# A change to a kernel

A Trainium2 kernel in Tile for eight cores. Each change is traced through the code before it is run; then its result is given, and at the end why.

## The inputs

From the reference program:

~~~python
kernel_name = 'mk_flamingo_gated_d1_seqx_r4_a90fb8'
~~~

The reference program's inputs, by name, type and shape, before any split over the cores:

~~~text
x: bfloat16 [2, 1024, 256]
ctx_1024: bfloat16 [2, 77, 256]
g_xattn: bfloat16 [1]
g_ffn: bfloat16 [1]
L0_xattn_Wq: bfloat16 [256, 256]
L0_xattn_bq: bfloat16 [256]
L0_xattn_Wk: bfloat16 [256, 256]
L0_xattn_bk: bfloat16 [256]
L0_xattn_Wv: bfloat16 [256, 256]
L0_xattn_bv: bfloat16 [256]
L0_xattn_Wo: bfloat16 [256, 256]
L0_xattn_bo: bfloat16 [256]
L0_ffn_Wg: bfloat16 [256, 8]
L0_ffn_W1: bfloat16 [8, 256, 512]
L0_ffn_W2: bfloat16 [8, 256, 512]
L0_ffn_W3: bfloat16 [8, 512, 256]
~~~

## The kernel

This version passes the check below.

~~~python
import concourse.bass as bass
from concourse import dve_ops, mybir
from concourse.libnrt import PhysicalAddress, get_dma_mask_from_physical, logical_to_physical_core_id
from concourse.kernels.custom_comms.operand import DstId, remote_transfer
F32, F16, BF, I32 = mybir.dt.float32, mybir.dt.float16, mybir.dt.bfloat16, mybir.dt.int32
ACT = mybir.ActivationFunctionType
ALU = mybir.AluOpType
AX = mybir.AxisListType
PE, AC, DV, PL = mybir.EngineType.PE, mybir.EngineType.Activation, mybir.EngineType.DVE, mybir.EngineType.Pool
def input_shard_spec():
    return {
        "x": ("core_a", ("core_b", "hbm"), None),
        "ctx_1024": ("core_a", None, None),
    }
def phys(lg, parity):
    return logical_to_physical_core_id(lg, parity, trn_type="TRN2")
def kernel(tc, ins, outs):
    nc = tc.nc
    out = outs[0]
    x, ctx = ins["x"], ins["ctx_1024"]
    S, SP = 77, 80
    I = lambda n: ins["L0_" + n]
    mm = nc.tensor.matmul
    TK = [slice(0, 128), slice(128, 256)]
    ENG = {PE, AC, DV, PL}
    with (
        tc.sbuf_pool(name="sb", bufs=1) as sb,
        tc.sbuf_pool(name="wk", bufs=2) as wk,
        tc.psum_pool(name="pa", bufs=1) as psa,
    ):
        def T(shape, dt, name):
            return sb.tile(shape, dt, name=name)
        acc = psa.tile([128, 512], F32, name="acc")
        py2 = [psa.tile([128, 2, 256], F32, name=f"py{i}") for i in range(2)]
        x_sb, ctx_sb = T([128, 2, 256], BF, "x_sb"), T([S, 256], BF, "ctx_sb")
        Wk, Wv, Wq, Wo = (T([128, 2, 256], BF, n) for n in ("Wk_", "Wv_", "Wq_", "Wo_"))
        Wg = T([128, 2, 9], BF, "Wg_")
        bqk, bvo, gts = T([4, 128], BF, "bqk"), T([128, 2, 256], BF, "bvo"), T([128, 2], BF, "gts")
        W1, W2, W3 = T([128, 8, 2, 512], BF, "W1_"), T([128, 8, 2, 512], BF, "W2_"), T([128, 8, 4, 256], BF, "W3_")
        idh, tri, ones, wz = (T([128, 128], F16, n) for n in ("idh", "tri", "ones", "wz"))
        hm8, hm = T([128, 8], F16, "hm8"), T([128, 8, SP], F16, "hm")
        ioti, iotr = T([128, 256], I32, "ioti"), T([128, 256], F16, "iotr")
        iotpi, iotp = T([128, 4], I32, "iotpi"), T([128, 4], F32, "iotp")
        epsc, zero8 = T([128, 1], F32, "epsc"), T([128, 8], F32, "zero8")
        Va = T([S, 16, 17], F16, "Va")
        st, mv, rs = T([128, 4, 6], F32, "st"), T([128, 4, 2], F32, "mv"), T([128, 4], F32, "rs")
        xn, xnT, xTr = T([128, 2, 256], F16, "xn"), T([128, 2, 2, 128], F16, "xnT"), T([128, 2, 2, 128], BF, "xTr")
        qT, cT = T([128, 2, 2, 128], F16, "qT"), T([128, 2, S], F16, "cT")
        bqkT, kt, Kbd = T([128, 4], F32, "bqkT"), T([128, 2, SP], F16, "kt"), T([128, 2, 8, SP], F16, "Kbd")
        nm_, PT = T([128, 2, 16], BF, "nm_"), T([S, 2, 16, 128], F16, "PT")
        x1, yn, tg = T([128, 2, 256], F16, "x1"), T([128, 2, 256], F16, "yn"), T([128, 2], F32, "tg")
        WoT, boT = T([128, 2, 256], BF, "WoT"), T([128, 2, 128], BF, "boT")
        Phi, Plo, ncs, lgX = T([128, 2, 9], F16, "Phi"), T([128, 2, 9], F16, "Plo"), T([128, 8], F32, "ncs"), T([128, 2, 9], F32, "lgX")
        l9, lgt, top = T([128, 2, 9], F32, "l9"), T([128, 2, 8], F32, "lgt"), T([128, 2, 8], F32, "top")
        M, R1 = T([128, 2, 8], F16, "M"), T([128, 2, 8], F32, "R1")
        cnti, basei, cum = T([1, 8], I32, "cnti"), T([1, 8], I32, "basei"), T([128, 8], F32, "cum")
        G, gm, GA = T([128, 2, 8], F32, "G"), T([128, 2, 2], F32, "gm"), T([128, 2, 2], F16, "GA")
        m1, th, hit = T([128, 2, 8], F32, "m1"), T([128, 2], F32, "th"), T([128, 2], F32, "hit")
        wA, wAh = T([128, 2, 2], F32, "wA"), T([128, 2, 2], F16, "wAh")
        gsb, wsb = T([128, 2, 256], F16, "gsb"), T([128, 2, 256], F16, "wsb")
        ypk, ysb = T([128, 2, 768], BF, "ypk"), T([128, 4, 256], BF, "ysb")
        mine = T([128, 2, 256], BF, "mine")
        every = [T([128, 8, 256], BF, f"every{t}") for t in range(2)]
        kc = lambda w: w.rearrange("(c p) n -> p c n", p=128)
        def evac(eng, dst, src):
            if eng == "a":
                nc.scalar.activation(dst, src, ACT.Identity)
            else:
                nc.vector.tensor_copy(dst, src)
        with (
            tc.psum_pool(name="ps", bufs=5) as psp,
            tc.manual_schedule(engines=ENG),
        ):
            def bank():
                return psp.tile([128, 512], F32, tag="b", name="b")
            def dummies(n):
                for _ in range(n):
                    mm(acc[:, 0:128], lhsT=wz[:], rhs=wz[:], start=True, stop=True)
            nc.sync.dma_start(out=x_sb[:], in_=x[0].rearrange("(t p) d -> p t d", t=2))
            nc.scalar.dma_start(out=ctx_sb[:], in_=ctx[0])
            nc.scalar.preload_act_table_set("natural_log_exp_and_others")
            nc.sync.dma_start(out=Wk[:], in_=kc(I("xattn_Wk")[:, :]))
            nc.sync.dma_start(out=Wq[:], in_=kc(I("xattn_Wq")[:, :]))
            nc.gpsimd.dma_start(out=bqk[2:4, :], in_=I("xattn_bk")[:].rearrange("(c p) -> c p", p=128))
            nc.gpsimd.dma_start(out=bqk[0:2, :], in_=I("xattn_bq")[:].rearrange("(c p) -> c p", p=128))
            nc.sync.dma_start(out=Wo[:], in_=kc(I("xattn_Wo")[:, :]))
            nc.sync.dma_start(out=Wv[:], in_=kc(I("xattn_Wv")[:, :]))
            nc.sync.dma_start(out=Wg[:, :, 0:8], in_=kc(I("ffn_Wg")[:, :]))
            for e in range(8):
                nc.sync.dma_start(out=W1[:, e], in_=kc(I("ffn_W1")[e]))
                nc.sync.dma_start(out=W2[:, e], in_=kc(I("ffn_W2")[e]))
                nc.sync.dma_start(out=W3[:, e], in_=kc(I("ffn_W3")[e]))
            nc.vector.memset(wz[:], 0.0)
            nc.vector.memset(ones[:], 1.0)
            nc.vector.memset(hm8[:], 0.25)
            nc.vector.memset(epsc[:], 1e-5)
            nc.vector.memset(zero8[:], 0.0)
            nc.vector.memset(Wg[:, :, 8:9], 1.0 / 256)
            nc.vector.memset(Va[:], 1.0)
            for i in range(2):
                nc.vector.memset(py2[i][:], 0.0)
            nc.gpsimd.affine_select(out=idh[:], in_=ones[:], compare_op=ALU.is_equal, fill=0.0, base=0,
                                    pattern=[[-1, 128]], channel_multiplier=1)
            nc.gpsimd.affine_select(out=hm8[:], in_=hm8[:], compare_op=ALU.is_ge, fill=0.0, base=0,
                                    pattern=[[-16, 8]], channel_multiplier=1)
            nc.gpsimd.affine_select(out=hm8[:], in_=hm8[:], compare_op=ALU.is_ge, fill=0.0, base=15,
                                    pattern=[[16, 8]], channel_multiplier=-1)
            nc.gpsimd.dma_start(out=bvo[:, 1, :], in_=I("xattn_bo")[:].partition_broadcast(128))
            nc.gpsimd.dma_start(out=bvo[:, 0, :], in_=I("xattn_bv")[:].partition_broadcast(128))
            nc.gpsimd.dma_start(out=gts[:, 0:1], in_=ins["g_xattn"][:].partition_broadcast(128))
            nc.gpsimd.dma_start(out=gts[:, 1:2], in_=ins["g_ffn"][:].partition_broadcast(128))
            nc.gpsimd.affine_select(out=tri[:], in_=ones[:], compare_op=ALU.is_ge, fill=0.0, base=0,
                                    pattern=[[1, 128]], channel_multiplier=-1)
            nc.gpsimd.iota(ioti[:], pattern=[[1, 256]], base=1, channel_multiplier=0)
            nc.gpsimd.iota(iotpi[:], pattern=[[128, 4]], base=1, channel_multiplier=1)
            nc.gpsimd.tensor_copy(iotr[:], ioti[:])
            nc.gpsimd.tensor_copy(iotp[:], iotpi[:])
            nc.scalar.activation(hm[:], hm8[:].unsqueeze(2).to_broadcast([128, 8, SP]), ACT.Identity)
            dummies(18)
            def stats(i, src):
                nc.vector.bn_stats(st[:, i, :], src)
                nc.vector.bn_aggr(mv[:, i, :], st[:, i, :])
            def rstd(i):
                nc.scalar.activation(rs[:, i:i + 1], mv[:, i, 1:2], ACT.Ln, bias=epsc[:])
                nc.scalar.activation(rs[:, i:i + 1], rs[:, i:i + 1], ACT.Exp, scale=-0.5)
            def norm(i, src, dst):
                nc.vector.tensor_scalar(dst, src, mv[:, i, 0:1], rs[:, i:i + 1], ALU.subtract, ALU.mult)
            def transp(src):
                p = bank()
                for c in range(2):
                    mm(p[:, c * 128:(c + 1) * 128], lhsT=src[:, c * 128:(c + 1) * 128], rhs=idh[:], start=True, stop=True)
                return p
            def Q_mm(t):
                p = bank()
                for m in range(2):
                    for c in range(2):
                        mm(p[:, m * 128:(m + 1) * 128], lhsT=Wq[:, c, m * 128:(m + 1) * 128], rhs=xnT[:, t, c, :], start=c == 0, stop=c == 1)
                nc.scalar.activation(qT[:, t, 0, :], p[:, 0:128], ACT.Identity, bias=bqkT[:, 0:1])
                nc.vector.tensor_scalar(qT[:, t, 1, :], p[:, 128:256], bqkT[:, 1:2], None, ALU.add)
            def smax(t, g):
                p = bank()
                m, h0 = g // 2, (g % 2) * 4
                mm(p[:, 0:4 * S].rearrange("p (h k) -> p h k", k=S), lhsT=qT[:, t, m, :], rhs=Kbd[:, m, h0:h0 + 4, 0:S], start=True, stop=True)
                nc.vector.tensor_reduce(
                    nm_[:, t, 4 * g:4 * g + 4], p[:, 0:4 * S].rearrange("p (h k) -> p h k", k=S), AX.X, ALU.max, negate=True)
            def probs(t, g):
                p = bank()
                m, h0 = g // 2, (g % 2) * 4
                for j in range(4):
                    h = 4 * g + j
                    sl = slice(j * 128, (j + 1) * 128)
                    mm(p[:S, sl], lhsT=Kbd[:, m, h0 + j, 0:S], rhs=qT[:, t, m, :], start=True, stop=False)
                    mm(p[:S, sl], lhsT=nm_[:, t, h:h + 1].to_broadcast([128, S]), rhs=idh[:], start=False, stop=True)
                nc.scalar.activation(PT[:, t, 4 * g:4 * g + 4, :].rearrange("p h k -> p (h k)"), p[:S, :], ACT.Exp)
            def av_mm(t, g, av):
                for j in range(4):
                    h = 4 * g + j
                    mm(av[:, h * 17:(h + 1) * 17], lhsT=PT[:, t, h, :], rhs=Va[:, h, :], start=True, stop=True)
            def o_part(av):
                av3 = av[:, 0:272].rearrange("p (h d) -> p h d", d=17)
                rc = wk.tile([128, 16], F32, name="rc")
                nc.vector.reciprocal(rc[:], av3[:, :, 16])
                o = wk.tile([128, 256], F16, name="o")
                nc.vector.tensor_tensor(out=o[:].rearrange("p (h d) -> p h d", d=16), in0=av3[:, :, 0:16],
                                        in1=rc[:].unsqueeze(2).to_broadcast([128, 16, 16]), op=ALU.mult)
                return o
            def oT_part(o, eng):
                p = transp(o)
                oT = wk.tile([128, 256], F16, name="oT")
                evac(eng, oT[:], p[:, 0:256])
                return oT
            def logits_mm(oT):
                p = bank()
                for c in range(2):
                    mm(p[:, 0:9], lhsT=boT[:, c, :], rhs=Wg[:, c, :], start=c == 0, stop=False)
                for c in range(2):
                    for i, P in enumerate((Phi, Plo)):
                        mm(p[:, 0:9], lhsT=oT[:, c * 128:(c + 1) * 128], rhs=P[:, c, :], start=False, stop=c == 1 and i == 1)
                return p
            def top2(t, p):
                nc.vector.scalar_tensor_tensor(out=l9[:, t, :], in0=p[:, 0:9], scalar=tg[:, 0:1], in1=lgX[:, t, :], op0=ALU.mult, op1=ALU.add)
                nc.vector.scalar_tensor_tensor(out=lgt[:, t, :], in0=ncs[:], scalar=l9[:, t, 8:9], in1=l9[:, t, 0:8], op0=ALU.mult, op1=ALU.add)
                nc.vector.max(top[:, t, :], lgt[:, t, :])
                nc.vector.tensor_scalar(M[:, t, :], lgt[:, t, :], top[:, t, 1:2], None, ALU.is_ge)
            def x1_mm(oT):
                p = bank()
                mm(p[:, 0:256], lhsT=idh[:], rhs=bvo[:, 1, :], start=True, stop=False)
                for c in range(2):
                    mm(p[:, 0:256], lhsT=oT[:, c * 128:(c + 1) * 128], rhs=Wo[:, c, :], start=False, stop=c == 1)
                return p
            def x1_ev(t, p):
                nc.vector.scalar_tensor_tensor(out=x1[:, t, :], in0=p[:, 0:256], scalar=tg[:, 0:1], in1=x_sb[:, t, :],
                                               op0=ALU.mult, op1=ALU.add)
            stats(0, x_sb[:, 0, :])
            p = bank()
            for c in range(2):
                mm(p[:, c * S:(c + 1) * S], lhsT=ctx_sb[:, c * 128:(c + 1) * 128], rhs=idh[:S, :S], start=True, stop=True)
            nc.vector.tensor_copy(cT[:].rearrange("p c n -> p (c n)"), p[:, 0:2 * S])
            rstd(0)
            stats(1, x_sb[:, 1, :])
            rstd(1)
            norm(0, x_sb[:, 0, :], xn[:, 0, :])
            pxr = [transp(x_sb[:, t, :]) for t in range(2)]
            evac("a", xTr[:, 0].rearrange("p c n -> p (c n)"), pxr[0][:, 0:256])
            pk = bank()
            for m in range(2):
                for c in range(2):
                    mm(pk[:, m * S:(m + 1) * S], lhsT=Wk[:, c, m * 128:(m + 1) * 128], rhs=cT[:, c, :], start=c == 0, stop=c == 1)
            pb = bank()
            mm(pb[:, 0:4], lhsT=bqk[:], rhs=idh[:4, :4], start=True, stop=True)
            nc.vector.tensor_copy(bqkT[:], pb[:, 0:4])
            for m in range(2):
                nc.vector.tensor_scalar(kt[:, m, 0:S], pk[:, m * S:(m + 1) * S], bqkT[:, 2 + m:3 + m], None, ALU.add)
                nc.vector.tensor_tensor(
                    out=Kbd[:, m, :, 0:S],
                    in0=kt[:, m, 0:S].unsqueeze(1).to_broadcast([128, 8, S]),
                    in1=hm[:, :, 0:S], op=ALU.mult)
                if m == 0:
                    norm(1, x_sb[:, 1, :], xn[:, 1, :])
            p = transp(xn[:, 0, :])
            evac("a", xnT[:, 0].rearrange("p c n -> p (c n)"), p[:, 0:256])
            dummies(4)
            Q_mm(0)
            p = transp(xn[:, 1, :])
            evac("a", xnT[:, 1].rearrange("p c n -> p (c n)"), p[:, 0:256])
            evac("a", xTr[:, 1].rearrange("p c n -> p (c n)"), pxr[1][:, 0:256])
            pw = bank()
            for c in range(2):
                for a in range(2):
                    mm(pw[:, c * 256 + a * 128:c * 256 + (a + 1) * 128], lhsT=Wo[:, a, c * 128:(c + 1) * 128], rhs=idh[:], start=True, stop=True)
            smax(0, 0)
            smax(0, 1)
            Q_mm(1)
            evac("a", WoT[:].rearrange("p c n -> p (c n)"), pw[:])
            smax(0, 2)
            probs(0, 0)
            smax(0, 3)
            pv_ = bank()
            for c in range(2):
                mm(pv_[:S, 0:256], lhsT=cT[:, c, :], rhs=Wv[:, c, :], start=c == 0, stop=False)
            mm(pv_[:S, 0:256], lhsT=idh[:S, :S], rhs=bvo[:S, 0, :], start=False, stop=True)
            probs(0, 1)
            nc.scalar.activation(Va[:, :, 0:16], pv_[:S, 0:256].rearrange("p (h d) -> p h d", d=16), ACT.Identity)
            smax(1, 0)
            pr = bank()
            for a in range(2):
                for c in range(2):
                    mm(pr[:, a * 9:(a + 1) * 9], lhsT=WoT[:, c, a * 128:(a + 1) * 128], rhs=Wg[:, c, :], start=c == 0, stop=c == 1)
            for t in range(2):
                for c in range(2):
                    mm(pr[:, 18 + t * 9:27 + t * 9], lhsT=xTr[:, t, c, :], rhs=Wg[:, c, :], start=c == 0, stop=c == 1)
            for c in range(2):
                mm(pr[:, 36:45], lhsT=ones[:], rhs=Wg[:, c, :], start=c == 0, stop=c == 1)
            for c in range(2):
                mm(pr[:, 64 + c * 128:192 + c * 128], lhsT=bvo[:, 1, c * 128:(c + 1) * 128], rhs=idh[:], start=True, stop=True)
            probs(0, 2)
            nc.scalar.activation(Phi[:].rearrange("p a n -> p (a n)"), pr[:, 0:18], ACT.Identity)
            nc.scalar.activation(lgX[:].rearrange("p t n -> p (t n)"), pr[:, 18:36], ACT.Identity)
            nc.scalar.activation(ncs[:], pr[:, 36:44], ACT.Identity, scale=-1.0)
            smax(1, 1)
            probs(0, 3)
            smax(1, 2)
            nc.vector.tensor_scalar(tg[:], gts[:], 30.0, None, ALU.min)
            nc.scalar.activation(tg[:], tg[:], ACT.Exp, scale=2.0)
            smax(1, 3)
            nc.vector.tensor_scalar(tg[:], tg[:], 1.0, None, ALU.add)
            nc.vector.tensor_tensor(out=Plo[:].rearrange("p a n -> p (a n)"), in0=pr[:, 0:18], in1=Phi[:].rearrange("p a n -> p (a n)"), op=ALU.subtract)
            nc.vector.reciprocal(tg[:], tg[:])
            nc.vector.tensor_copy(boT[:].rearrange("p a n -> p (a n)"), pr[:, 64:320])
            nc.vector.tensor_scalar(tg[:], tg[:], -2.0, 1.0, ALU.mult, ALU.add)
            av0 = bank()
            probs(1, 0)
            av_mm(0, 0, av0)
            av_mm(0, 1, av0)
            probs(1, 1)
            av_mm(0, 2, av0)
            av_mm(0, 3, av0)
            probs(1, 2)
            o0 = o_part(av0)
            av1 = bank()
            av_mm(1, 0, av1)
            probs(1, 3)
            oT0 = oT_part(o0, "v")
            av_mm(1, 1, av1)
            lg0 = logits_mm(oT0)
            px0 = x1_mm(oT0)
            av_mm(1, 2, av1)
            top2(0, lg0)
            x1_ev(0, px0)
            av_mm(1, 3, av1)
            o1 = o_part(av1)
            oT1 = oT_part(o1, "a")
            stats(2, x1[:, 0, :])
            rstd(2)
            prk = bank()
            mm(prk[:, 0:8], lhsT=tri[:], rhs=M[:, 0, :], start=True, stop=True)
            nc.vector.tensor_tensor(out=R1[:, 0, :], in0=prk[:, 0:8], in1=M[:, 0, :], op=ALU.mult)
            lg1 = logits_mm(oT1)
            px1 = x1_mm(oT1)
            norm(2, x1[:, 0, :], yn[:, 0, :])
            top2(1, lg1)
            mm(prk[:, 8:16], lhsT=tri[:], rhs=M[:, 1, :], start=True, stop=False)
            mm(prk[:, 8:16], lhsT=ones[:], rhs=M[:, 0, :], start=False, stop=True)
            for t in range(2):
                mm(prk[:, 16:24], lhsT=ones[:], rhs=M[:, t, :], start=t == 0, stop=t == 1)
            x1_ev(1, px1)
            stats(3, x1[:, 1, :])
            rstd(3)
            nc.vector.tensor_scalar(cnti[:], prk[0:1, 16:24], 1.0, None, ALU.max)
            nc.vector.tensor_tensor(out=R1[:, 1, :], in0=prk[:, 8:16], in1=M[:, 1, :], op=ALU.mult)
            nc.vector.tensor_copy(cum[:], prk[:, 16:24])
        with (
            tc.sbuf_pool(name="mk", bufs=2) as mk,
            tc.psum_pool(name="pm", bufs=1) as pm,
            tc.manual_schedule(engines=ENG),
        ):
            kr = {}
            for eng, vals in ((nc.tensor, (1,)), (nc.scalar, (1, 2, 4, 256, 260)), (nc.vector, (1, 4, 256, 260))):
                kr[eng] = {v: eng.to_reg(v) for v in vals}
            _, n_e = nc.values_load_multi_w_load_instructions(
                cnti[0:1, 0:8], engines=[PE, AC, DV], min_val=1, max_val=256,
                skip_runtime_bounds_check_because="a sum of a 0/1 mask over 256 tokens, at least 1")
            def pat(eng, n, step, num):
                k = kr[eng]
                return [(k[1], n), (k[step] if step else 0, k[num]), (0, k[1]), (0, k[1])]
            def shapes(e):
                q = 3 * (e % 4)
                rp = nc.tensor.shape_register(q)
                nc.tensor.move_shape([rp], [pat(nc.tensor, n_e[e], 0, 1)])
                ra = [nc.scalar.shape_register(q + i) for i in range(3)]
                nc.scalar.move_shape(ra, [pat(nc.scalar, n_e[e], 256, 4), pat(nc.scalar, n_e[e], 260, 4), pat(nc.scalar, n_e[e], 256, 2)])
                rd = [nc.vector.shape_register(q + i) for i in range(2)]
                nc.vector.move_shape(rd, [pat(nc.vector, n_e[e], 256, 4), pat(nc.vector, n_e[e], 260, 4)])
                return rp, ra, rd
            def perm(e):
                t_ = mk.tile([128, 2, 256], BF, name="perm", bufs=4)
                for t in range(2):
                    nc.vector.tensor_scalar(t_[:, t, :], iotr[:], R1[:, t, e:e + 1], None, ALU.is_equal)
                return t_
            def gather(e):
                p = pm.tile([128, 2, 256], F32, tag="xg", name="pxg")
                rp, ra, _ = R[e]
                for c in range(2):
                    for t in range(2):
                        mm(p[:, c, :].shape_from_register(rp), lhsT=yn[:, t, c * 128:(c + 1) * 128],
                           rhs=perms[e][:, t, :].shape_from_register(rp), start=t == 0, stop=t == 1)
                g = mk.tile([128, 2, 256], BF, name="xg", bufs=3)
                nc.scalar.activation(g[:].shape_from_register(ra[2]), p[:].shape_from_register(ra[2]), ACT.Identity)
                return g
            def up(W, e, g, tag):
                p = pm.tile([128, 4, 256], F32, tag=tag, name="p" + tag)
                rp = R[e][0]
                for j in range(4):
                    for c in range(2):
                        mm(p[:, j, :].shape_from_register(rp), lhsT=W[:, e, c, j * 128:(j + 1) * 128],
                           rhs=g[:, c, :].shape_from_register(rp), start=c == 0, stop=c == 1)
                return p
            def bcast(src, dst):
                for k in range(2):
                    for t in range(2):
                        mm(acc[:, k * 256 + t * 128:k * 256 + (t + 1) * 128], lhsT=src[:, t, k:k + 1].to_broadcast([128, 128]),
                           rhs=idh[:], start=True, stop=True)
                nc.scalar.activation(dst[:].rearrange("p k n -> p (k n)"), acc[:], ACT.Identity)
            def slots():
                nc.vector.tensor_tensor_scan(G[:, 0, :], cum[:], zero8[:], 0.0, ALU.add, ALU.add)
                nc.vector.tensor_tensor(out=cum[:], in0=G[:, 0, :], in1=cum[:], op=ALU.subtract)
                nc.vector.tensor_scalar(basei[:], cum[0:1, :], 512.0, None, ALU.min)
                nc.vector.tensor_tensor(out=G[:], in0=M[:], in1=cum[:].unsqueeze(1).to_broadcast([128, 2, 8]), op=ALU.mult)
                nc.vector.tensor_tensor(out=G[:], in0=G[:], in1=R1[:], op=ALU.add)
                nc.vector.tensor_reduce(gm[:, :, 0], G[:], AX.X, ALU.max)
                nc.vector.tensor_reduce(gm[:, :, 1], G[:], AX.X, ALU.add)
                nc.vector.tensor_tensor(out=gm[:, :, 1], in0=gm[:, :, 1], in1=gm[:, :, 0], op=ALU.subtract)
                nc.vector.tensor_copy(GA[:], gm[:])
            def diff(t):
                nc.vector.scalar_tensor_tensor(out=th[:, t:t + 1], in0=top[:, t, 0:1], scalar=top[:, t, 1:2], in1=rs[:, 2 + t:3 + t],
                                               op0=ALU.subtract, op1=ALU.mult)
            def weights():
                for t in range(2):
                    nc.vector.tensor_scalar(m1[:, t, :], lgt[:, t, :], top[:, t, 0:1], None, ALU.is_equal)
                for t in range(2):
                    nc.vector.scalar_tensor_tensor(out=G[:, t, :], in0=G[:, t, :], scalar=gm[:, t, 0:1], in1=m1[:, t, :],
                                                   op0=ALU.is_equal, op1=ALU.mult, accum_out=hit[:, t:t + 1])
                nc.vector.tensor_scalar(hit[:], hit[:], -0.5, None, ALU.add)
                nc.vector.tensor_tensor(out=hit[:], in0=hit[:], in1=th[:], op=ALU.mult)
                nc.vector.tensor_scalar(wAh[:, :, 0], hit[:], 0.5, None, ALU.add)
                nc.vector.tensor_scalar(wAh[:, :, 1], hit[:], -1.0, 0.5, ALU.mult, ALU.add)
            ohs = {}
            def onehot(b):
                ab = []
                for k, eng in enumerate((nc.vector, nc.vector)):
                    o_ = mk.tile([128, 256], F16, name=f"oh{k}")
                    eng.scalar_tensor_tensor(out=o_[:], in0=gsb[:, k, :], scalar=iotp[:, b:b + 1], in1=wsb[:, k, :],
                                             op0=ALU.is_equal, op1=ALU.mult)
                    ab.append(o_)
                oh = ohs[b] = mk.tile([128, 256], F16, name="oh", bufs=4)
                nc.gpsimd.tensor_tensor(out=oh[:], in0=ab[0][:], in1=ab[1][:], op=ALU.add)
            R, xgs, hs, perms = {}, {}, {}, {}
            perms[0] = perm(0)
            norm(3, x1[:, 1, :], yn[:, 1, :])
            R[0] = shapes(0)
            xgs[0] = gather(0)
            perms[1] = perm(1)
            R[1] = shapes(1)
            xgs[1] = gather(1)
            slots()
            for t in range(2):
                diff(t)
            _, base = nc.values_load_multi_w_load_instructions(
                basei[0:1, 0:8], engines=[AC], min_val=0, max_val=512,
                skip_runtime_bounds_check_because="clamped to 512")
            perms[2] = perm(2)
            for e in range(9):
                if e < 8:
                    rp, ra, rd = R[e]
                    pu = up(W1, e, xgs[e], "u")
                    su = mk.tile([128, 4, 260], BF, name="su")
                    nc.scalar.activation(su[:, :, 0:256].shape_from_register(ra[1]), pu[:].shape_from_register(ra[0]), ACT.Silu)
                    pv = up(W2, e, xgs[e], "v")
                    if e + 2 < 8:
                        R[e + 2] = shapes(e + 2)
                        xgs[e + 2] = gather(e + 2)
                    h = hs[e] = mk.tile([128, 4, 256], BF, name="hT")
                    nc.vector.custom_op(dve_ops.TENSOR_TENSOR_REDUCE, out=h[:].shape_from_register(rd[0]),
                                        in0=pv[:].shape_from_register(rd[0]), in1=su[:, :, 0:256].shape_from_register(rd[1]), s1=1.0)
                    if e + 3 < 8:
                        perms[e + 3] = perm(e + 3)
                if e == 0:
                    nc.scalar.activation(th[:], th[:], ACT.Tanh, scale=0.5)
                    weights()
                if e >= 1:
                    f = e - 1
                    py = py2[f % 2]
                    rf = R[f][0]
                    for c in range(2):
                        for j in range(4):
                            mm(py[:, c, :].shape_from_register(rf), lhsT=W3[:, f, j, c * 128:(c + 1) * 128],
                               rhs=hs[f][:, j, :].shape_from_register(rf), start=j == 0, stop=j == 3)
                    nc.scalar.activation(ypk[:, :, bass.ds(base[f], 256)], py[:], ACT.Identity)
                if e == 1:
                    bcast(GA, gsb)
                if e == 2:
                    bcast(wAh, wsb)
                if 3 <= e < 7:
                    onehot(e - 3)
            pt = [pm.tile([128, 4, 256], F32, tag="u", name="pt0")[:, 0, :], pm.tile([128, 4, 256], F32, tag="v", name="pt1")[:, 0, :],
                  pm.tile([128, 2, 256], F32, tag="xg", name="pt2")[:, 0, :], py2[0][:, 0, :]]
            for b in range(4):
                for c in range(2):
                    mm(pt[b][:, c * 128:(c + 1) * 128], lhsT=ypk[:, c, b * 128:(b + 1) * 128], rhs=idh[:], start=True, stop=True)
                evac("av"[b % 2], ysb[:, b, :], pt[b])
            for t in range(2):
                for b in range(4):
                    mm(acc[:, t * 256:(t + 1) * 256], lhsT=ohs[b][:, TK[t]], rhs=ysb[:, b, :],
                       start=b == 0 and t == 0, stop=b == 3, skip_group_check=True)
            flat = out.rearrange("b s d -> (b s) d").rearrange("(r t p) d -> t p r d", r=8, t=2)
            with tc.collective(replica_groups=[list(range(8))], shared_outs=[e[:] for e in every], sems=2) as cc:
                for t in range(2):
                    nc.vector.scalar_tensor_tensor(out=mine[:, t, :], in0=acc[:, t * 256:(t + 1) * 256], scalar=tg[:, 1:2],
                                                   in1=x1[:, t, :], op0=ALU.mult, op1=ALU.add)
                for arm in tc.SwitchCoreId([PL, mybir.EngineType.SP, AC], n=512):
                    rank = arm.logical % 8
                    lead = arm.logical - rank
                    me, dst = arm.pa.phys, phys(lead, arm.node_id_4)
                    if rank != 0:
                        pa = PhysicalAddress.from_phys(dst)
                        for t in range(2):
                            cc.remote_dma_fused([remote_transfer(
                                dst_ids=[DstId(rid=pa.rid, pnc=pa.pnc)],
                                dma_engine_mask=get_dma_mask_from_physical(me, dst),
                                remote_sem=cc.sems[t].sem,
                                src=mine[:, t, :],
                                dst=every[t][:, rank, :])])
                    else:
                        cc.wait_entry_barrier(synchronizes=[])
                        for t in range(2):
                            tot = sum(bin(get_dma_mask_from_physical(phys(lead + r, arm.node_id_4), me)).count("1")
                                      for r in range(1, 8))
                            cc.wait_inc(cc.sems[t], tot, acquire=[every[t][:]])
                        for t in range(2):
                            nc.scalar.dma_start(out=flat[t, :, 0, :], in_=mine[:, t, :])
                        for t in range(2):
                            nc.sync.dma_start(out=flat[t, :, 1:8, :], in_=every[t][:, 1:8, :])
~~~

## The check

Each version is built for the chip and then run in the instruction-level simulator with its race detector on. The run must end, and the outputs must be finite and agree with the reference within bounds. A version can fail by a data race, a semaphore race, a deadlock, NaN or inf, wrong values, a read of memory that it has not written, or a refusal by the build. The simulator fills memory that was never written with NaN and refuses most reads of bytes that still belong to an earlier tile. Tile gives a tile its slot at its first write; tiles of one tag take their slots in the order in which the code first writes them, while other ready work may be reordered; a deadlock over slots is found when the kernel is built.

## Change 1, to the kernel above

~~~diff
--- before.py
+++ after.py
@@ -76,6 +76,7 @@
             def dummies(n):
                 for _ in range(n):
                     mm(acc[:, 0:128], lhsT=wz[:], rhs=wz[:], start=True, stop=True)
+            nc.vector.memset(Wg[:, :, 8:9], 1.0 / 256)
             nc.sync.dma_start(out=x_sb[:], in_=x[0].rearrange("(t p) d -> p t d", t=2))
             nc.scalar.dma_start(out=ctx_sb[:], in_=ctx[0])
             nc.scalar.preload_act_table_set("natural_log_exp_and_others")
@@ -95,7 +96,6 @@
             nc.vector.memset(hm8[:], 0.25)
             nc.vector.memset(epsc[:], 1e-5)
             nc.vector.memset(zero8[:], 0.0)
-            nc.vector.memset(Wg[:, :, 8:9], 1.0 / 256)
             nc.vector.memset(Va[:], 1.0)
             for i in range(2):
                 nc.vector.memset(py2[i][:], 0.0)
@@ -177,10 +177,11 @@
                     for i, P in enumerate((Phi, Plo)):
                         mm(p[:, 0:9], lhsT=oT[:, c * 128:(c + 1) * 128], rhs=P[:, c, :], start=False, stop=c == 1 and i == 1)
                 return p
-            def top2(t, p):
+            def top2(t, p, between):
                 nc.vector.scalar_tensor_tensor(out=l9[:, t, :], in0=p[:, 0:9], scalar=tg[:, 0:1], in1=lgX[:, t, :], op0=ALU.mult, op1=ALU.add)
                 nc.vector.scalar_tensor_tensor(out=lgt[:, t, :], in0=ncs[:], scalar=l9[:, t, 8:9], in1=l9[:, t, 0:8], op0=ALU.mult, op1=ALU.add)
                 nc.vector.max(top[:, t, :], lgt[:, t, :])
+                between()
                 nc.vector.tensor_scalar(M[:, t, :], lgt[:, t, :], top[:, t, 1:2], None, ALU.is_ge)
             def x1_mm(oT):
                 p = bank()
@@ -285,28 +286,28 @@
             lg0 = logits_mm(oT0)
             px0 = x1_mm(oT0)
             av_mm(1, 2, av1)
-            top2(0, lg0)
-            x1_ev(0, px0)
+            top2(0, lg0, lambda: None)
             av_mm(1, 3, av1)
             o1 = o_part(av1)
             oT1 = oT_part(o1, "a")
+            x1_ev(0, px0)
             stats(2, x1[:, 0, :])
             rstd(2)
             prk = bank()
             mm(prk[:, 0:8], lhsT=tri[:], rhs=M[:, 0, :], start=True, stop=True)
-            nc.vector.tensor_tensor(out=R1[:, 0, :], in0=prk[:, 0:8], in1=M[:, 0, :], op=ALU.mult)
             lg1 = logits_mm(oT1)
             px1 = x1_mm(oT1)
-            norm(2, x1[:, 0, :], yn[:, 0, :])
-            top2(1, lg1)
+            nc.vector.tensor_tensor(out=R1[:, 0, :], in0=prk[:, 0:8], in1=M[:, 0, :], op=ALU.mult)
+            top2(1, lg1, lambda: x1_ev(1, px1))
             mm(prk[:, 8:16], lhsT=tri[:], rhs=M[:, 1, :], start=True, stop=False)
             mm(prk[:, 8:16], lhsT=ones[:], rhs=M[:, 0, :], start=False, stop=True)
             for t in range(2):
                 mm(prk[:, 16:24], lhsT=ones[:], rhs=M[:, t, :], start=t == 0, stop=t == 1)
-            x1_ev(1, px1)
-            stats(3, x1[:, 1, :])
+            nc.vector.bn_stats(st[:, 3, :], x1[:, 1, :])
+            nc.vector.tensor_scalar(cnti[:], prk[0:1, 16:24], 1.0, None, ALU.max)
+            nc.vector.bn_aggr(mv[:, 3, :], st[:, 3, :])
             rstd(3)
-            nc.vector.tensor_scalar(cnti[:], prk[0:1, 16:24], 1.0, None, ALU.max)
+            nc.scalar.preload_act_table_set("silu_and_others")
             nc.vector.tensor_tensor(out=R1[:, 1, :], in0=prk[:, 8:16], in1=M[:, 1, :], op=ALU.mult)
             nc.vector.tensor_copy(cum[:], prk[:, 16:24])
         with (
@@ -317,9 +318,6 @@
             kr = {}
             for eng, vals in ((nc.tensor, (1,)), (nc.scalar, (1, 2, 4, 256, 260)), (nc.vector, (1, 4, 256, 260))):
                 kr[eng] = {v: eng.to_reg(v) for v in vals}
-            _, n_e = nc.values_load_multi_w_load_instructions(
-                cnti[0:1, 0:8], engines=[PE, AC, DV], min_val=1, max_val=256,
-                skip_runtime_bounds_check_because="a sum of a 0/1 mask over 256 tokens, at least 1")
             def pat(eng, n, step, num):
                 k = kr[eng]
                 return [(k[1], n), (k[step] if step else 0, k[num]), (0, k[1]), (0, k[1])]
@@ -386,17 +384,19 @@
                 nc.vector.tensor_scalar(wAh[:, :, 1], hit[:], -1.0, 0.5, ALU.mult, ALU.add)
             ohs = {}
             def onehot(b):
-                ab = []
-                for k, eng in enumerate((nc.vector, nc.vector)):
-                    o_ = mk.tile([128, 256], F16, name=f"oh{k}")
-                    eng.scalar_tensor_tensor(out=o_[:], in0=gsb[:, k, :], scalar=iotp[:, b:b + 1], in1=wsb[:, k, :],
-                                             op0=ALU.is_equal, op1=ALU.mult)
-                    ab.append(o_)
+                ab = [mk.tile([128, 256], F16, name=f"oh{k}") for k in range(2)]
+                nc.vector.scalar_tensor_tensor(out=ab[0][:], in0=gsb[:, 0, :], scalar=iotp[:, b:b + 1], in1=wsb[:, 0, :],
+                                               op0=ALU.is_equal, op1=ALU.mult)
+                nc.vector.tensor_scalar(ab[1][:], gsb[:, 1, :], iotp[:, b:b + 1], None, ALU.is_equal)
                 oh = ohs[b] = mk.tile([128, 256], F16, name="oh", bufs=4)
+                nc.gpsimd.tensor_tensor(out=ab[1][:], in0=ab[1][:], in1=wsb[:, 1, :], op=ALU.mult)
                 nc.gpsimd.tensor_tensor(out=oh[:], in0=ab[0][:], in1=ab[1][:], op=ALU.add)
             R, xgs, hs, perms = {}, {}, {}, {}
             perms[0] = perm(0)
             norm(3, x1[:, 1, :], yn[:, 1, :])
+            _, n_e = nc.values_load_multi_w_load_instructions(
+                cnti[0:1, 0:8], engines=[PE, AC, DV], min_val=1, max_val=256,
+                skip_runtime_bounds_check_because="a sum of a 0/1 mask over 256 tokens, at least 1")
             R[0] = shapes(0)
             xgs[0] = gather(0)
             perms[1] = perm(1)
@@ -406,7 +406,7 @@
             for t in range(2):
                 diff(t)
             _, base = nc.values_load_multi_w_load_instructions(
-                basei[0:1, 0:8], engines=[AC], min_val=0, max_val=512,
+                basei[0:1, 0:8], engines=[AC, DV], min_val=0, max_val=512,
                 skip_runtime_bounds_check_because="clamped to 512")
             perms[2] = perm(2)
             for e in range(9):
@@ -435,7 +435,11 @@
                         for j in range(4):
                             mm(py[:, c, :].shape_from_register(rf), lhsT=W3[:, f, j, c * 128:(c + 1) * 128],
                                rhs=hs[f][:, j, :].shape_from_register(rf), start=j == 0, stop=j == 3)
-                    nc.scalar.activation(ypk[:, :, bass.ds(base[f], 256)], py[:], ACT.Identity)
+                    if f < 7:
+                        nc.scalar.activation(ypk[:, :, bass.ds(base[f], 256)], py[:], ACT.Identity)
+                    else:
+                        nc.scalar.activation(ypk[:, 0, bass.ds(base[f], 256)], py[:, 0, :], ACT.Identity)
+                        nc.vector.tensor_copy(ypk[:, 1, bass.ds(base[f], 256)], py[:, 1, :])
                 if e == 1:
                     bcast(GA, gsb)
                 if e == 2:
~~~

### Trace

1. The hunks, in order.
 - Hunks 1 and 2: the memset of `Wg[:, :, 8:9]` moves ahead of the first DMA.
 - Hunk 3: `top2` gains a callback `between()`, run after `nc.vector.max` and before the `M` write.
 - Hunk 4: `x1_ev(0, px0)` moves behind `oT_part(o1, "a")`. The `R1[:, 0, :]` product moves behind `x1_mm(oT1)`. The line `norm(2, x1[:, 0, :], yn[:, 0, :])` goes away. `x1_ev(1, px1)` becomes the callback. `stats(3, ...)` is split around `cnti`. A preload of `silu_and_others` is added.
 - Hunks 5 and 7: the load of `n_e` moves behind `perm(0)` and `norm(3, ...)`.
 - Hunk 6: `onehot` splits its second product between Vector and GpSimd, on tags `oh0`, `oh1`, `oh`.
 - Hunk 8: `base` is also loaded on DV.
 - Hunk 9: for f = 7 the `py` evacuation splits between Scalar and Vector.

2. `Wg`: does the earlier memset collide with the weight load? The memset writes column 8 of each of two chunks, and `Wg[:, :, 0:8]` takes columns 0 to 7, so no byte is shared. The readers `rhs=Wg[:, c, :]` come later, after both writers, and the tracked dependencies make them wait for both. Closed.

3. The `b` slots, five of them. First writes from the last head groups onward: av0, probs(1,0), probs(1,1), probs(1,2), av1, probs(1,3), transpose of o0, lg0, px0, transpose of o1, prk, lg1, px1. Can the later release of px0 block a first write?
 - Before the transpose of o1, the last five tiles are av1, probs(1,3), the first transpose, lg0 and px0. That transpose needs `o1`, whose producer `o_part(av1)` is the last reader of av1, so a slot frees without px0.
 - prk can take the slot of probs(1,3), freed by an Exp on Scalar. lg1 and px1 can take those of the first transpose and lg0, whose readers `oT_part(o0, "v")` and `top2(0, lg0, ...)` stand earlier on Vector.
 - `x1_ev(0, px0)` itself needs only px0, `tg` and `x_sb`.
 No cycle over slots.

4. Vector against TensorE around `top2(1, ...)`. `between` runs `x1_ev(1, px1)` before the `M[:, 1, :]` write. TensorE produces px1 before `mm(prk[:, 8:16], lhsT=tri[:], rhs=M[:, 1, :], ...)`, so Vector can finish `x1_ev` and then `M`, and TensorE goes on. `R1[:, 0, :]` reads prk columns 0 to 7, written by a matmul that needs only `M[:, 0, :]`. It sits on Vector ahead of `top2(1)`, and the next prk write needs M1, later on that queue; Tile orders the same-bank pair. No loop.

5. The `stats(3)` split: `bn_stats` of `x1[:, 1, :]` follows `x1_ev(1)`, `cnti` reads `prk[0:1, 16:24]` after the count matmuls, then `bn_aggr` fills `mv[:, 3, :]` before `rstd(3)`. The same bytes are written ahead of each reader. The preload stands after the last Ln/Exp pair, and later Scalar functions are Identity, Silu and Tanh; the back end, by the Trainium skill's ScalarE page, places a load ahead of any activation that needs one.

6. The removed `norm(2, ...)`: who writes `yn[:, 0, :]` now? `norm(i, src, dst)` writes only its `dst`. Calls in the changed version, by hand:
 - `norm(0, x_sb[:, 0, :], xn[:, 0, :])` writes xn.
 - `norm(1, x_sb[:, 1, :], xn[:, 1, :])` writes xn.
 - `norm(3, x1[:, 1, :], yn[:, 1, :])`, a context line behind `perms[0] = perm(0)`, writes the second half of yn.
 - The plus lines of every hunk hold no call with index 2 and no other write into yn. The memsets cover `wz`, `ones`, `hm8`, `epsc`, `zero8`, `Wg`, `Va` and `py2`, not yn.
 So columns 0 to 255 of the tile `yn` (F16, [128, 2, 256]), 512 bytes per partition, have no writer. yn comes from pool `sb` with one buffer and its own name, so no other tile's write supplies them.

7. Who reads them? `gather(0)` runs c = 0, 1 and t = 0, 1. Its first matmul is `lhsT=yn[:, t, c * 128:(c + 1) * 128]` with t = 0, c = 0: `yn[:, 0, 0:128]`, all 128 partitions. c = 1 reads `yn[:, 0, 128:256]`. A middle trip, `gather(4)` at e = 2, and the last, `gather(7)` at e = 5, read the same columns. `perms[e][:, 0, :]` is a 0/1 mask, and NaN times 0 is NaN, so even columns with no selected token would be spoiled. `xgs[0]`, `pu`, `su`, `h`, `py` and the output follow. Nothing conditional guards the read; it happens on every schedule at the first gather.

8. Moved `n_e` load: its first user is `shapes(0)`, directly after it, and `pat`, `perm` and `norm(3)` do not need it earlier. `cnti` is written in the first block. Closed.

9. `onehot`: Vector writes `ab[0]` and `ab[1]`. GpSimd multiplies `ab[1]` in place by `wsb[:, 1, :]` and adds. All operands are SBUF F16, which GpSimd may touch, and each partition's data stays on one Q7 core. The value equals the fused form, (gsb == slot) times weight. Two buffers per `oh0`/`oh1` turn over as GpSimd finishes.

10. The f = 7 split: `py2[1]` is 2 x 256 x 4 = 2,048 bytes, one bank. Scalar and Vector both read it, a pair that the Trainium skill's PSUM page says collides in one bank and quadrant. Both accesses go through one tile, and Tile orders two engines on one bank of a tensor. `base` now exists on DV for the Vector offset. The chunk-1 write, 256 columns from `base[7]` of at most 512, ends by 768. In bounds.

11. Weighing: the reordered banks, the Vector/TensorE order, `onehot` and the bank split each close. The lost `norm(2, ...)` does not: its bytes have no writer and are consumed by the first gather matmul, certain on every schedule. No printed line shows a build refusal ahead of that. The expected failure is a read of never-written memory; the NaN fill would carry it on to the output were the read let through.

Verdict before the run: it reads memory that it has not written, or goes out of bounds (chance of passing: 3 in 100).

### Result

The version read memory that it had not written, or went out of bounds.

~~~text
concourse.bass_interp.WorkerFailure: Worker process crashed during simulation: 1 (exit code 1), 2 (exit code 1), 3 (exit code 1), 4 (exit code 1), 5 (exit code 1), 6 (exit code 1), 7 (exit code 1), 8 (exit code 1)
Worker 1 raised RuntimeError: Attempt to read data for sbuf tensor yn_146 (id: 46) accessed memory that's uninitialized
(The other workers' errors are in this exception's `raised`, and on stderr.)
~~~

## Trying a fix

Steps 6 and 7 found this fault: `yn_146` is the tile `yn`, whose first half, `yn[:, 0, :]`, lost its writer. A repair must supply `norm(2, ...)` after `rstd(2)` and before `gather(0)`; behind `top2(1, ...)` the earlier mask order stays.

~~~diff
--- before.py
+++ after.py
@@ -300,4 +300,5 @@
             nc.vector.tensor_tensor(out=R1[:, 0, :], in0=prk[:, 0:8], in1=M[:, 0, :], op=ALU.mult)
             top2(1, lg1, lambda: x1_ev(1, px1))
+            norm(2, x1[:, 0, :], yn[:, 0, :])
             mm(prk[:, 8:16], lhsT=tri[:], rhs=M[:, 1, :], start=True, stop=False)
             mm(prk[:, 8:16], lhsT=ones[:], rhs=M[:, 0, :], start=False, stop=True)
~~~

The restored line writes all 256 columns of `yn[:, 0, :]` on 128 partitions. Its inputs, `mv[:, 2, :]`, `rs[:, 2:3]` and `x1[:, 0, :]`, are produced earlier in the code, and it takes no `b` slot, so no wait cycle arises. The eight workers were already simulating, so the build had passed. What remains is a fault hidden behind the first read, in the split `onehot` or the f = 7 evacuation; both were traced as sound. Chance of passing: 93 in 100.

The patched version passed the check.

The run confirms that the added line closes the read and that the patched version passes with the change's other edits kept together; no hunk was tested alone, and the patched version was not run on a chip. The patch cures the fault. On Vector `norm(2, ...)` now stands ahead of `bn_stats` and `cnti`, so both follow its wait for `rs[:, 2:3]`; beside `norm(3, ...)` in the second block was another place.

## Why change 1 failed

The deciding rule is that a version can fail by a read of memory that it has not written; it comes from the check's description. Here the reader is a matmul. Before the change, `norm(2, x1[:, 0, :], yn[:, 0, :])` behind `px1 = x1_mm(oT1)` filled these bytes ahead of every gather.

A chip would be harmed as well (not run): by the code, the matmul would take leftover SBUF contents as the normalised activations of the first token tile, so the expert inputs would be wrong.

The trace in hindsight. The forecast was right. Step 6 decided it by listing every `norm` call, and step 7 by following the bytes to their first read.

Step 3 is false in its list "First writes from the last head groups onward: av0, probs(1,0), probs(1,1), probs(1,2), av1, probs(1,3)". In the code `probs(1, 0)` issues its matmuls before `av_mm(0, 0, av0)`, so the first writes run probs(1,0), av0, probs(1,1). The no-cycle finding does not rest on that pair, since the tiles it weighs come later.

Step 1 is false in its last hunk numbers. The diff has eight hunks: the load of `n_e` leaves in hunk 5 and returns in hunk 6 beside the `onehot` edit, `base` on DV is hunk 7, and the f = 7 split is hunk 8. The edits themselves are described correctly, so no later step changes.

The patched version keeps the other edits of the change and passed, which settles for the simulator the doubts over slots, `onehot`, `base` on DV and the split evacuation, taken together.

To carry over. When a change moves or reorders a run of calls, pair each removed call with an added one, and for any left unpaired list every remaining writer of its destination slice before the first reader of that slice.
